# A change to a kernel

A Trainium2 kernel in Tile for eight cores. Each change is traced through the code before it is run; then its result is given, and at the end why.

## The inputs

From the reference program:

~~~python
kernel_name = 'mk_seq_preln_d2_jaxref_r8_9f8cfd'
~~~

The reference program's inputs, by name, type and shape, before any split over the cores:

~~~text
L0_attn_x: bfloat16 [4, 512, 256]
L0_attn_q_kernel: bfloat16 [16, 256, 128]
L0_attn_kv_kernel: bfloat16 [2, 8, 256, 128]
L0_attn_out_kernel: bfloat16 [16, 128, 256]
L0_attn_q_norm_scale: bfloat16 [128]
L0_attn_k_norm_scale: bfloat16 [128]
L0_ffn_gate_w: bfloat16 [16, 256]
L0_ffn_w1: bfloat16 [16, 352, 256]
L0_ffn_w2: bfloat16 [16, 256, 176]
L0_ffn_shared_w1: bfloat16 [704, 256]
L0_ffn_shared_w2: bfloat16 [256, 352]
L1_attn_Wq: bfloat16 [256, 256]
L1_attn_Wk: bfloat16 [256, 256]
L1_attn_Wv: bfloat16 [256, 256]
L1_attn_Wo: bfloat16 [256, 256]
L1_attn_bo: bfloat16 [256]
L1_ffn_w1: bfloat16 [1024, 256]
L1_ffn_b1: bfloat16 [1024]
L1_ffn_w2: bfloat16 [256, 1024]
L1_ffn_b2: bfloat16 [256]
~~~

## The kernel

This version passes the check below. Parts that the changes do not touch are left out, as marked.

~~~python
import math
import ml_dtypes
import numpy as np
from concourse import bass, mybir
from concourse.libnrt import get_dma_mask_from_physical, logical_to_physical_core_id
BF, F16, F32, I32 = mybir.dt.bfloat16, mybir.dt.float16, mybir.dt.float32, mybir.dt.int32
ACT = mybir.ActivationFunctionType
ALU = mybir.AluOpType
AX = mybir.AxisListType
POOL = mybir.EngineType.Pool
# ... lines 11 to 17 stand in the diff
        "L0_attn_x": (("core_a", "core_b"), None, None),
        "L0_attn_q_kernel": ("hbm", None, None),
        "L0_attn_kv_kernel": (None, "hbm", None, None),
        "L0_attn_out_kernel": ("hbm", None, None),
        "L0_ffn_w1": (CORES, None, None),
        "L0_ffn_w2": (CORES, None, None),
# ... lines 24 to 26 left out
def _const_tables():
    bf = ml_dtypes.bfloat16
    ident = np.eye(128, dtype=np.float32)
    blk = np.kron(np.eye(2), np.full((64, 64), 1.0 / 128.0)).astype(np.float32)
    p = np.arange(128)[:, None]
    c = np.arange(128)[None, :]
    masks = np.concatenate([(p <= c), (p > c)], axis=1).astype(np.float32)
# ... lines 34 to 36 left out
    ang = (np.arange(512, dtype=np.float32)[None, :] / ts[:, None]).astype(np.float32)
    cos = np.concatenate([np.cos(ang)] * 2, axis=0)
    sin = np.concatenate([np.sin(ang)] * 2, axis=0)
    big = np.concatenate([ident, blk, masks, negm, negm], axis=1).astype(bf)
    big16 = np.concatenate([ident, cos, sin], axis=1).astype(np.float16)
    flat = np.full((8, 3, 128), 16, np.int64)
# ... lines 43 to 53 stand in the diff
        pid=phys % 8,
        routing_id=arm.pa.rid,
        dma_engine_mask=get_dma_mask_from_physical(arm.pa.phys, phys),
    )
def kernel(tc, ins, outs):
# ... lines 59 to 70 stand in the diff
        def T(shape, dt, name):
            return cp.tile(shape, dt, name=name)
        sp = st.enter_context(tc.sbuf_pool(name="small", bufs=4))
        p0cm = tc.sbuf_pool(name="l0", bufs=1)
        l0p = p0cm.__enter__()
        def T0(shape, dt, name):
            return l0p.tile(shape, dt, name=name)
# ... lines 78 to 93 stand in the diff
        big = T([128, 1024], BF, "big")
        S.dma_start(out=big[:], in_=big_d[:, :])
        ident, blk, masks = big[:, 0:128], big[:, 128:256], big[:, 256:512]
        negm2 = big[:, 512:1024].rearrange("p (a b) -> p a b", a=2)
        wq = T0([128, 8, 2, 128], BF, "wq")
        SY.dma_start(out=wq[:], in_=ins["L0_attn_q_kernel"].rearrange("n (p k) h -> p n k h", k=2))
        wv = T0([128, 4, 2, 128], BF, "wv")
        SY.dma_start(out=wv[:], in_=kvd[1].rearrange("n (p k) h -> p n k h", k=2))
# ... lines 102 to 108 left out
        SY.dma_start(out=nat1[96:128, :, 2, :], in_=sw1[bass.ds(pid * 32, 32)])
# ... lines 110 to 116 left out
        SY.dma_start(out=nat2[:, :, 352:384], in_=sw2[:, :, bass.ds(pid * 32, 32)])
        f1n = T0([128, 256], BF, "f1n")
        SY.dma_start(out=f1n[:], in_=ins["L1_ffn_w1"])
        f2n = T0([128, 2, 128], BF, "f2n")
        SY.dma_start(out=f2n[:], in_=ins["L1_ffn_w2"].rearrange("(k p) f -> p k f", p=128))
        natc = T0([128, 2, 256], BF, "natc")
        SY.dma_start(out=natc[0:96], in_=sw1[256:352])
        natc2 = T0([128, 2, 96], BF, "natc2")
        SY.dma_start(out=natc2[:], in_=sw2[:, :, 256:352])
        gwn = T0([16, 256], BF, "gwn")
        SY.dma_start(out=gwn[:], in_=ins["L0_ffn_gate_w"])
        wo = T0([128, 8, 256], BF, "wo")
        SY.dma_start(out=wo[:], in_=ins["L0_attn_out_kernel"].rearrange("n h d -> h n d"))
        xown = T([128, 2, 256], BF, "xown")
        SY.dma_start(out=xown[:], in_=xd[bass.ds(half * 256, 256)].rearrange("(t p) d -> p t d", p=128))
        l1w = T([128, 4, 2, 256], BF, "l1w")
        for i, nm in enumerate(("L1_attn_Wq", "L1_attn_Wk", "L1_attn_Wv")):
            SY.dma_start(out=l1w[:, i], in_=ins[nm].rearrange("(p k) c -> p k c", k=2))
        SY.dma_start(out=l1w[:, 3], in_=ins["L1_attn_Wo"].rearrange("(k p) c -> p k c", p=128))
        sel = T([128, 25 * 128], BF, "sel")
# ... lines 137 to 142 stand in the diff
        G.memset(epst[:, 0:1], 1e-5)
# ... lines 144 to 172 stand in the diff
        w2c = T([128, 256], BF, "w2c")
        gT = T([128, 2, 16], BF, "gT")
        xnT = T0([128, 2, 512], F16, "xnT")
# ... lines 176 to 190 stand in the diff
            dT = dstT.rearrange("p k (t c) -> p k t c", c=128)
            for t0 in range(0, ntile, step):
                mv = sp.tile([128, step, 2], F32, name="mv", tag=f"mv{step}")
                for t in range(step):
                    bs = sp.tile([128, 6], F32, name="bs")
# ... lines 196 to 203 stand in the diff
                for t in range(step):
                    for k in range(2):
                        P.transpose(pt[:, k, t, :], dst[:, t0 + t, k::2], ident16)
                V.tensor_copy(dT[:, :, t0 : t0 + step, :], pt[:])
        def unsafe_flag(rcp, n, psum, tag, bufs=1):
            ok = sp.tile([128, n], F32, name="ok", tag=f"ok{n}")
            V.tensor_scalar(ok[:], rcp, SUM_HI, None, op0=ALU.is_le)
            cnt = sp.tile([128, 1], F32, name="cnt")
            V.scalar_tensor_tensor(ok[:], rcp, SUM_LO, ok[:], op0=ALU.is_ge, op1=ALU.mult)
            V.tensor_reduce(cnt[:], ok[:], axis=AX.X, op=ALU.add)
            ps = psum.tile([1, 1], F32, name="flg", tag=tag, bufs=bufs)
            P.matmul(ps[:], lhsT=cnt[:], rhs=onesf[:, 0:1], start=True, stop=True)
            fl = sp.tile([1, 1], I32, name="fl")
            V.tensor_scalar(fl[:], ps[:], 128.0 * n - 0.5, None, op0=ALU.is_lt)
            return nc.values_load(fl[:], min_val=0, max_val=1)
        with tc.psum_pool(name="ps0", bufs=1, reuse_waits="tile") as ps0, tc.sbuf_pool(name="w0", bufs=2, reuse_waits="tile") as wp:
# ... lines 220 to 281 stand in the diff
                    for k in range(2):
                        blocks.append(nat1[:, g, j, k::2])
            for j in range(3):
# ... lines 285 to 377 stand in the diff
                kf = kT[:].rearrange("p g s t -> p (g s t)")
                qf = qT[:].rearrange("p n s t -> p (n s t)")
                vf = va[:].rearrange("p j g h -> p j (g h)")
                ef = enc[:].rearrange("p t n h -> p t (n h)")
                with tc.For_i(0, 2, 1) as kp:
                    kk = xn[:].rearrange("p t d -> p (t d)").rearrange("p (s t) -> p s t", s=2)
                    V.tensor_copy(kk.rearrange("p s t -> p (s t)"), kf[:, bass.ds(kp * 1024, 1024)])
                    with tc.For_i(0, 2, 1) as h:
                        qq = xin[:].bitcast(F16).rearrange("p t d -> p (t d)").rearrange("p (s t) -> p s t", s=2)
                        V.tensor_copy(qq.rearrange("p s t -> p (s t)"), qf[:, bass.ds(kp * 2048 + h * 1024, 1024)])
                        for i in range(2):
                            b = slice(64 * i, 64 * i + 64)
                            for t in range(4):
                                js = [j for j in (t - 1, t) if j >= 0]
                                n_ = len(js)
# ... lines 393 to 405 stand in the diff
                                V.tensor_reduce(mx[:], sm[:, 0:n_, :], axis=AX.XY, op=ALU.max, negate=True)
                                pb = wp.tile([128, 2, 128], BF, name="pb", bufs=1)
# ... lines 408 to 414 stand in the diff
                                    P.matmul(o[:], lhsT=pj[:], rhs=vf[:, j, bass.ds(kp * 258 + 129 * i, 129)], start=c == 0, stop=c == n_ - 1)
# ... lines 416 to 432 stand in the diff
            with tc.collective(replica_groups=ALL, shared_outs=[dst[:]], sems=1, stream=stream) as cc:
                (recv,) = cc.sems
                for arm in tc.SwitchCoreId(n=128, engines=[POOL]):
                    rank = arm.logical % 8
# ... lines 437 to 453 stand in the diff
                    P.matmul(lg[:, t, :], lhsT=xmT[:, k, 128 * t : 128 * t + 128], rhs=gT[:, k, :], start=k == 0, stop=k == 1)
            comb = T([128, 2, 17], BF, "comb")
# ... lines 456 to 475 stand in the diff
            y = [pt([128, 256], F32, f"y{t}") for t in range(2)]
            for i in range(25):
                r, j = divmod(i, 3)
                n = 128 if i < 24 else 96
                gu = pt([128, 2, 256], F32, "gu", 3)
                for g in range(2):
                    for k in range(2):
                        if i < 24:
                            c0 = ((j * 2 + g) * 2 + k) * 128
                            w = every[:, r, c0 : c0 + 128]
                        else:
                            w = wc[:, g, k, :]
                        P.matmul(gu[0:n, g, :], lhsT=w, rhs=xmT[:, k, :], start=k == 0, stop=k == 1)
# ... lines 489 to 497 stand in the diff
                V.tensor_tensor(ac[0:n], cb[0:n], hh[0:n], op=ALU.mult)
                w2 = every[:, r, 1536 + 256 * j : 1792 + 256 * j] if i < 24 else w2c[0:96, :]
                for t in range(2):
                    P.matmul(y[t][:], lhsT=ac[0:n, 128 * t : 128 * t + 128], rhs=w2, start=i == 0, stop=i == 24)
            act_table(SET_LN_EXP)
            for t in range(2):
                V.tensor_tensor(x2[:, t, :], x1[:, t, :], y[t][:], op=ALU.add)
# ... lines 505 to 517 stand in the diff
            xl = T([128, 2, 256], F16, "xl")
            with tc.high_priority():
                layer_norm(x2, 2, xl, ps2, ("o0", "o1"), xlT[:])
            pair_exchange(xpT, lambda rank: xlT[:], "x1")
            q1T = T2([128, 4, 256], F16, "q1T")
# ... lines 523 to 527 left out
            def project(i, h, src, dst, copy):
                ps = pj_bank()
# ... lines 530 to 667 left out
        with tc.collective(replica_groups=ALL, shared_outs=[gath[:]], sems=1, stream="out") as cc:
            (recv,) = cc.sems
            for arm in tc.SwitchCoreId(n=128, engines=[POOL]):
                rank = arm.logical % 8
                if rank:
                    cc.remote_dma(gath[:, rank], outb[:], remote_sem=recv, **_peer(arm, 0))
                else:
                    cc.wait_entry_barrier(synchronizes=[])
# ... lines 676 to 680 left out
                    cc.wait_inc(recv, total, acquire=[gath[:]])
        od = outs[0].rearrange("b t d -> (b t) d").rearrange("(r t p) d -> p r t d", p=128, t=2)
        S.dma_start(out=od[:, 0], in_=outb[:])
        SY.dma_start(out=od[:, 1:8], in_=gath[:, 1:8])
~~~

## The check

Each version is built for the chip and then run in the instruction-level simulator with its race detector on. The run must end, and the outputs must be finite and agree with the reference within bounds. A version can fail by a data race, a semaphore race, a deadlock, NaN or inf, wrong values, a read of memory that it has not written, or a refusal by the build. The simulator fills memory that was never written with NaN and refuses most reads of bytes that still belong to an earlier tile. Tile gives a tile its slot at its first write; tiles of one tag take their slots in the order in which the code first writes them, while other ready work may be reordered; a deadlock over slots is found when the kernel is built. The race detector takes semaphore waits and drains, with what follows from them, as order. Queue order serves between TensorE's matmuls and transposes, except in the row-tile case below; on another engine it does not order a compute instruction's write after an earlier compute instruction's read, whatever the distance. It also counts as data races, when nothing orders them, two engines on one PSUM bank and 32-partition quadrant, reads included; two matmuls from different row tiles of one tiling mode into one bank and quadrant; and two Pool instructions in which different Q7 cores both read or both write the same 16 partitions, the cores being counted from each operand's start partition. A wait on an engine's compute instruction covers its earlier compute instructions. Most reads of SBUF or PSUM bytes last written under another tensor's name are refused, padding included.

## Change 1, to the kernel above

~~~diff
--- before.py
+++ after.py
@@ -11,7 +11,7 @@
 ALL = [list(range(8))]
 CORES = ("core_a", "core_b", "hbm")
 ATTN_SCALE = 0.08838834764831845
-SET_EXP, SET_LN_EXP, SET_GELU = 0, 6, 10
+SET_EXP, SET_LN_EXP, SET_GELU, SET_SILU = 0, 6, 10, 18
 SUM_LO, SUM_HI = 1e-30, 1e30
 def input_shard_spec():
     return {
@@ -43,11 +43,11 @@
     for r in range(8):
         f = np.arange(352)
         flat[r].reshape(-1)[:352] = 2 * r + f // 176
-    sel = np.zeros((17, 25, 128), np.float32)
+    sel = np.zeros((128, 25, 128), np.float32)
     for k, row in enumerate(flat.reshape(24, 128)):
         sel[row, k, np.arange(128)] = 1.0
     sel[16, 24, :] = 1.0
-    return big, big16, sel.reshape(17, 25 * 128).astype(bf)
+    return big, big16, sel.reshape(128, 25 * 128).astype(bf)
 def _peer(arm, rank):
     phys = logical_to_physical_core_id(arm.logical - arm.logical % 8 + rank)
     return dict(
@@ -59,12 +59,15 @@
     nc = tc.nc
     ins = {k: v[:] for k, v in ins.items()}
     V, S, G, P, SY = nc.vector, nc.scalar, nc.gpsimd, nc.tensor, nc.sync
-    pid = nc.partition_id()
+    with tc.high_priority():
+        pid = nc.sync.partition_id()
+        vhalf = nc.vector.partition_id() % 2
     half = pid % 2
     big_np, big16_np, sel_np = _const_tables()
     big_d = nc.inline_tensor(big_np, name="ktab")
     big16_d = nc.inline_tensor(big16_np, name="ktab16")
     sel_d = nc.inline_tensor(sel_np, name="ksel")
+    zero_d = nc.inline_tensor(np.zeros((128, 2048), sel_np.dtype), name="kzero")
     import contextlib
     with contextlib.ExitStack() as st:
         cp = st.enter_context(tc.sbuf_pool(name="consts", bufs=1))
@@ -78,16 +81,18 @@
         def act_table(set_id):
             ld = mybir.InstLoadActFuncSet(name=nc.get_next_instruction_name(), act_func_set_id=set_id, ins=[], outs=[])
             return tc.keep_in_program_order(S.add_instruction(ld))
-        act_table(SET_LN_EXP)
         xin = T0([128, 4, 256], BF, "xin")
         xd = ins["L0_attn_x"].rearrange("b t d -> (b t) d")
-        SY.dma_start(out=xin[:], in_=xd.rearrange("(t p) d -> p t d", p=128))
+        xdt = xd.rearrange("(t p) d -> p t d", p=128)
+        SY.dma_start(out=xin[:, 0:2], in_=xdt[:, 0:2])
+        S.dma_start(out=xin[:, 2:4], in_=xdt[:, 2:4])
         kvd = ins["L0_attn_kv_kernel"]
         wk = T0([128, 4, 2, 128], BF, "wk")
         SY.dma_start(out=wk[:], in_=kvd[0].rearrange("n (p k) h -> p n k h", k=2))
         gq = T0([64, 2, 2], BF, "gq")
         for i, nm in ((1, "L0_attn_k_norm_scale"), (0, "L0_attn_q_norm_scale")):
             S.dma_start(out=gq[:, i, :], in_=ins[nm].rearrange("(s p) -> p s", s=2))
+        act_table(SET_LN_EXP)
         big16 = T([128, 128 + 1024], F16, "big16")
         SY.dma_start(out=big16[:], in_=big16_d[:, :])
         ident16, cosT, sinT = big16[:, 0:128], big16[:, 128:640], big16[:, 640:1152]
@@ -137,6 +142,8 @@
         brow = T([128, 1024], BF, "brow")
         ones1 = T([128, 256], BF, "ones1")
         G.memset(ones1[:], 1.0)
+        econst = T([128, 2, 16], F32, "econst")
+        G.memset(econst[:], math.e)
         onesf = T([128, 128], F32, "onesf")
         G.memset(onesf[:], 1.0)
         epst = T([128, 4], F32, "epst")
@@ -144,29 +151,17 @@
         G.memset(epst[:, 1:2], 1e-6)
         G.memset(epst[:, 2:3], math.log(ATTN_SCALE))
         gqf = T0([128, 2, 3], F32, "gqf")
-        for hb in range(2):
-            V.tensor_copy(gqf[64 * hb : 64 * hb + 64, :, 0:2], gq[:])
-        V.tensor_scalar(gqf[:, :, 2], gqf[:, :, 1], -1.0, None, op0=ALU.mult)
         tabs = T0([128, 2, 4, 512], F16, "tabs")
-        for i in (1, 0):
-            for c, (src, col) in enumerate(((cosT, 0), (cosT, 1), (sinT, 0), (sinT, 2))):
-                if i == 1:
-                    V.tensor_scalar(tabs[:, i, c, :], src, gqf[:, i, col : col + 1], None, op0=ALU.mult)
-                else:
-                    S.activation(tabs[:, i, c, :], src, ACT.Copy, scale=gqf[:, i, col : col + 1])
         wpad = T([128, 2, 2, 16, 32], BF, "wpad")
-        G.memset(wpad[:], 0.0)
-        G.memset(brow[:], 0.0)
-        G.memset(sel[:], 0.0)
-        SY.dma_start(out=sel[0:17, :], in_=sel_d[:, :])
+        SY.dma_start(out=wpad[:].rearrange("p i k n c -> p (i k n c)"), in_=zero_d[:, :])
+        SY.dma_start(out=sel[:], in_=sel_d[:, :])
+        SY.dma_start(out=brow[1:128, :], in_=zero_d[1:128, 0:1024])
         SY.dma_start(out=brow[0:1, :], in_=ins["L1_ffn_b1"].unsqueeze(0))
         bob2 = T([128, 2, 256], BF, "bob2")
         SY.dma_start(out=bob2[:, 0, :], in_=ins["L1_attn_bo"].unsqueeze(0).to_broadcast([128, 256]))
         SY.dma_start(out=bob2[:, 1, :], in_=ins["L1_ffn_b2"].unsqueeze(0).to_broadcast([128, 256]))
         va = T([128, 4, 4, 129], F16, "va")
         G.memset(va[:, :, :, 128:129], 1.0)
-        v1a = T([128, 4, 16, 17], F16, "v1a")
-        G.memset(v1a[:, :, :, 16:17], 1.0)
         every = T([128, 8, 2822], BF, "every")
         slot = T0([128, 2822], BF, "slot")
         wc = T([128, 2, 2, 96], BF, "wc")
@@ -176,15 +171,13 @@
         qT = T0([128, 4, 2, 512], F16, "qT")
         kT = T0([128, 2, 2, 512], F16, "kT")
         rk = T0([128, 16], F32, "rk")
+        send = T([128, 2, 256], F16, "send")
         PT = T0([128, 4, 4, 2, 256], BF, "PT")
         enc = T0([128, 4, 8, 128], F16, "enc")
         rca = T([128, 32], F32, "rca")
-        encT = T0([128, 4, 8, 128], F16, "encT")
-        part = T([128, 4, 256], F16, "part")
         prec = T([128, 2, 256], F16, "prec")
         x1 = T([128, 2, 256], F32, "x1")
         x2 = T([128, 2, 256], F32, "x2")
-        x3 = T([128, 2, 256], F32, "x3")
         xlT = T([128, 2, 256], F16, "xlT")
         xpT = T([128, 2, 256], F16, "xpT")
         def layer_norm(src, ntile, dst, psum, tag, dstT, step=1):
@@ -196,8 +189,7 @@
                     V.bn_stats(bs[:], src[:, t0 + t, :])
                     V.bn_aggr(mv[:, t, :], bs[:])
                 rs = sp.tile([128, step], F32, name="rs", tag=f"rs{step}")
-                S.activation(rs[:], mv[:, :, 1], ACT.Ln, bias=epst[:, 0:1])
-                S.activation(rs[:], rs[:], ACT.Exp, scale=-0.5)
+                G.tensor_scalar(rs[:], mv[:, :, 1], 1e-5, -0.5, op0=ALU.add, op1=ALU.pow)
                 for t in range(step):
                     V.tensor_scalar(dst[:, t0 + t, :], src[:, t0 + t, :], mv[:, t, 0:1], rs[:, t : t + 1], op0=ALU.subtract, op1=ALU.mult)
                 pt = psum.tile([128, 2, step, 128], F16, name="lnT", tag=tag[(t0 // step) % len(tag)])
@@ -220,62 +212,85 @@
             def pt(shape, dt, tag, bufs=1):
                 return ps0.tile(shape, dt, name=tag, tag=tag, bufs=bufs)
             xn = T0([128, 4, 256], F16, "xn")
-            with tc.high_priority():
-                layer_norm(xin, 4, xn, ps0, ("pv0", "pv1"), xnT[:], step=2)
+            mv = T0([128, 4, 2], F32, "mv0")
+            rs = T0([128, 4], F32, "rs0")
             wkr = T0([128, 2, 2, 2, 2, 64], BF, "wkr")
             wqr = T0([128, 4, 2, 2, 2, 64], BF, "wqr")
-            with tc.high_priority():
-                for kp in range(2):
+            partA = T0([128, 4, 256], F16, "partA")
+            fa = T0([128, 2], F32, "fa")
+            tl = {}
+            def first(key, shape, dt, bufs):
+                if key not in tl:
+                    tl[key] = wp.tile(shape, dt, name=key[0], bufs=bufs)
+                return tl[key]
+            def TB(e, i, c):
+                col = (0, 1, 0, 2)[c]
+                src = sinT if c >= 2 else cosT
+                sc_ = gqf[:, i, (0, 1, 0, 2)[c] : (0, 1, 0, 2)[c] + 1]
+                if e is S:
+                    S.activation(tabs[:, i, c, :], src, ACT.Copy, scale=sc_)
+                else:
+                    e.tensor_scalar(tabs[:, i, c, :], src, sc_, None, op0=ALU.mult)
+            def AR(e, n):
+                for s in range(2):
+                    if n < 2:
+                        V.tensor_copy(wkr[:, n, s], wk[:, 2 * n : 2 * n + 2, :, 64 * s : 64 * s + 64].rearrange("p i k c -> p k i c"))
+                    else:
+                        n0 = 4 * ((n - 2) // 2) + n % 2
+                        V.tensor_copy(wqr[:, n - 2, s], wq[:, n0 : n0 + 3 : 2, :, 64 * s : 64 * s + 64].rearrange("p i k c -> p k i c"))
+            def PJ(e, n, s):
+                w = wkr[:, n] if n < 2 else wqr[:, n - 2]
+                if s == 0:
+                    tl["pj", n] = pt([128, 2, 512], F32, "sc", 2)
+                for k in range(2):
+                    P.matmul(tl["pj", n][:, s, :], lhsT=w[:, s, k].rearrange("p i c -> p (i c)"), rhs=xnT[:, k, :], start=k == 0, stop=k == 1)
+            def CP(e, n, s):
+                S.copy(first(("qs", n), [128, 2, 512], F16, 4)[:, s, :], tl["pj", n][:, s, :])
+            def SQ(e, n, s):
+                qs, sq = tl["qs", n][:, s, :], first(("sq", n), [128, 2, 512], BF, 5)[:, s, :]
+                if e is S:
+                    S.activation(sq, qs, ACT.Square)
+                else:
+                    e.tensor_tensor(sq, qs, qs, op=ALU.mult)
+            def rot(n):
+                return (1, kT[:, n]) if n < 2 else (0, qT[:, n - 2])
+            def RU(e, n):
+                gi, dst = rot(n)
+                V.tensor_tensor(dst, tl["qs", n][:], tabs[:, gi, 0:2, :], op=ALU.mult)
+            def RW(e, n):
+                gi, dst = rot(n)
+                for s in range(2):
+                    V.tensor_tensor(first(("w", n), [128, 2, 512], F16, 4)[:, 1 - s, :], tl["qs", n][:, s, :], tabs[:, gi, 2 + s, :], op=ALU.mult)
+            def RA(e, n):
+                gi, dst = rot(n)
+                V.tensor_tensor(dst, dst, tl["w", n][:], op=ALU.add)
+            def SSK(e, n):
+                tl["ssk", n] = pt([128, 8], F32, "a", 4)
+                for j in range(4):
                     for s in range(2):
-                        V.tensor_copy(wkr[:, kp, s], wk[:, 2 * kp : 2 * kp + 2, :, 64 * s : 64 * s + 64].rearrange("p i k c -> p k i c"))
-            def rope_pair(w, gi, dst, pool=True):
-                qs = wp.tile([128, 2, 512], F16, name="qs")
-                sq = wp.tile([128, 2, 512], BF, name="sq")
+                        P.matmul(tl["ssk", n][:, 2 * j : 2 * j + 2], lhsT=tl["sq", n][:, s, 128 * j : 128 * j + 128], rhs=blk[:, 0::64], start=s == 0, stop=s == 1)
+            def RK(e, n):
+                r = rk[:, 8 * n : 8 * n + 8]
+                S.activation(r, tl["ssk", n][:], ACT.Ln, bias=epst[:, 1:2])
+                S.activation(r, r, ACT.Exp, scale=-0.5, bias=epst[:, 2:3])
+            def SS(e, n):
+                tl["ss", n] = pt([128, 512], F32, "a", 4)
                 for s in range(2):
-                    ps = pt([128, 512], F32, "proj", 2)
-                    for k in range(2):
-                        P.matmul(ps[:], lhsT=w[:, s, k].rearrange("p i c -> p (i c)"), rhs=xnT[:, k, :], start=k == 0, stop=k == 1)
-                    S.copy(qs[:, s, :], ps[:])
-                    if pool:
-                        G.tensor_tensor(sq[:, s, :], qs[:, s, :], qs[:, s, :], op=ALU.mult)
-                    else:
-                        S.activation(sq[:, s, :], ps[:], ACT.Square)
-                w_ = wp.tile([128, 2, 512], F16, name="w_")
-                V.tensor_tensor(dst, qs[:], tabs[:, gi, 0:2, :], op=ALU.mult)
-                V.tensor_tensor(w_[:, 0, :], qs[:, 1, :], tabs[:, gi, 3, :], op=ALU.mult)
-                V.tensor_tensor(w_[:, 1, :], qs[:, 0, :], tabs[:, gi, 2, :], op=ALU.mult)
-                V.tensor_tensor(dst, dst, w_[:], op=ALU.add)
-                return sq
-            ssk = pt([128, 16], F32, "pv1")
-            for kp in range(2):
-                sq = rope_pair(wkr[:, kp], 1, kT[:, kp])
-                for j in range(4):
-                    c0 = kp * 8 + j * 2
-                    for s in range(2):
-                        P.matmul(ssk[:, c0 : c0 + 2], lhsT=sq[:, s, 128 * j : 128 * j + 128], rhs=blk[:, 0::64], start=s == 0, stop=s == 1)
-            S.activation(rk[:], ssk[:], ACT.Ln, bias=epst[:, 1:2])
-            S.activation(rk[:], rk[:], ACT.Exp, scale=-0.5, bias=epst[:, 2:3])
-            def q_pair(kp, h):
-                dst = qT[:, 2 * kp + h]
-                for s in range(2):
-                    V.tensor_copy(wqr[:, 2 * kp + h, s], wq[:, 4 * kp + h : 4 * kp + h + 3 : 2, :, 64 * s : 64 * s + 64].rearrange("p i k c -> p k i c"))
-                sq = rope_pair(wqr[:, 2 * kp + h], 0, dst, kp == 0)
-                ss = pt([128, 512], F32, "proj", 2)
-                for s in range(2):
-                    P.matmul(ss[:], lhsT=blk, rhs=sq[:, s, :], start=s == 0, stop=s == 1)
-                ln = wp.tile([128, 512], F32, name="ln", bufs=1)
-                S.activation(ln[:], ss[:], ACT.Ln, bias=epst[:, 1:2])
-                r = wp.tile([128, 512], F16, name="r")
-                S.activation(r[:], ln[:], ACT.Exp, scale=-0.5)
-                V.tensor_tensor(dst, dst, r[:].unsqueeze(1).to_broadcast([128, 2, 512]), op=ALU.mult)
-            q_pair(0, 0)
-            q_pair(0, 1)
-            for j in range(4):
-                ps = pt([128, 512], F32, "proj", 2)
+                    P.matmul(tl["ss", n][:], lhsT=blk, rhs=tl["sq", n][:, s, :], start=s == 0, stop=s == 1)
+            def LN(e, n):
+                S.activation(tl["ss", n][:], tl["ss", n][:], ACT.Ln, bias=epst[:, 1:2])
+            def EX(e, n):
+                tl["r", n] = wp.tile([128, 512], F16, name="r", bufs=2)
+                S.activation(tl["r", n][:], tl["ss", n][:], ACT.Exp, scale=-0.5)
+            def QS(e, n):
+                dst = qT[:, n - 2]
+                V.tensor_tensor(dst, dst, tl["r", n][:].unsqueeze(1).to_broadcast([128, 2, 512]), op=ALU.mult)
+            def VP(e, j):
+                tl["v", j] = pt([128, 512], F32, "a", 4)
                 for k in range(2):
-                    P.matmul(ps[:], lhsT=xnT[:, k, 128 * j : 128 * j + 128], rhs=wv[:, :, k, :], start=k == 0, stop=k == 1)
-                S.copy(va[:, j, :, 0:128], ps[:].rearrange("p (g h) -> p g h", g=4))
-            ntp = [1]
+                    P.matmul(tl["v", j][:], lhsT=xnT[:, k, 128 * j : 128 * j + 128], rhs=wv[:, :, k, :], start=k == 0, stop=k == 1)
+            def VC(e, j):
+                S.copy(va[:, j, :, 0:128], tl["v", j][:].rearrange("p (g h) -> p g h", g=4))
             blocks = []
             for j in range(3):
                 for g in range(2):
@@ -285,93 +300,177 @@
                 for hh in range(2):
                     blocks.append(nat2[:, hh, 128 * j : 128 * j + 128])
             blocks += [f1n[:, 0::2], f1n[:, 1::2], f2n[:, 0, :], f2n[:, 1, :]]
-            for b0 in range(0, 22, 8):
-                bl = blocks[b0 : b0 + 8]
-                tp = pt([128, 8, 128], BF, f"pv{ntp[0] % 2}")
-                ntp[0] += 1
-                for i, b in enumerate(bl):
-                    P.transpose(tp[:, i, :], b, ident)
-                S.copy(slot[:, b0 * 128 : (b0 + len(bl)) * 128], tp[:, 0 : len(bl), :].rearrange("p a b -> p (a b)"))
-            tp = pt([128, 8, 128], BF, f"pv{ntp[0] % 2}")
-            for g in range(2):
+            def WT(e, b):
+                tl["wt", b] = pt([128, 8, 128], BF, "a", 4)
+                for i, blck in enumerate(blocks[8 * b : 8 * b + 8]):
+                    P.transpose(tl["wt", b][:, i, :], blck, ident)
+            def WC(e, b):
+                n = len(blocks[8 * b : 8 * b + 8])
+                S.copy(slot[:, b * 1024 : b * 1024 + n * 128], tl["wt", b][:, 0:n, :].rearrange("p a b -> p (a b)"))
+            def LW(e):
+                tl["lw"] = tp = pt([128, 8, 128], BF, "a", 4)
+                for g in range(2):
+                    for k in range(2):
+                        P.transpose(tp[:, g * 2 + k, 0:96], natc[0:96, g, k::2], ident[0:96, 0:96])
+                for hh in range(2):
+                    P.transpose(tp[0:96, 4 + hh, :], natc2[:, hh, :], ident)
                 for k in range(2):
-                    P.transpose(tp[:, g * 2 + k, 0:96], natc[0:96, g, k::2], ident[0:96, 0:96])
-            for hh in range(2):
-                P.transpose(tp[0:96, 4 + hh, :], natc2[:, hh, :], ident)
-            for k in range(2):
-                P.transpose(tp[:, 6 + k, 0:16], gwn[:, k::2], ident[0:16, 0:16])
-            V.tensor_copy(wc[:].rearrange("p g k c -> p (g k) c"), tp[:, 0:4, 0:96])
-            V.tensor_copy(w2c[0:96, :], tp[0:96, 4:6, :].rearrange("p a b -> p (a b)"))
-            V.tensor_copy(gT[:], tp[:, 6:8, 0:16])
-            fa = T0([128, 2], F32, "fa")
-            V.tensor_reduce(fa[:, 0:1], f1n[:], axis=AX.X, op=ALU.add, apply_absolute_value=True)
-            V.tensor_reduce(fa[:, 1:2], f2n[:], axis=AX.XY, op=ALU.add, apply_absolute_value=True)
-            for c in range(3):
-                term = slot[:, 2816 + 2 * c : 2818 + 2 * c]
-                V.tensor_copy(term, fa[:])
-                if c < 2:
-                    V.tensor_tensor(fa[:], fa[:], term, op=ALU.subtract)
-            with tc.collective(replica_groups=ALL, shared_outs=[every[:]], sems=1) as cc:
-                (recv,) = cc.sems
-                inc = cc.remote_dma_broadcast_einops(every[:], slot[:], remote_sem=recv, repeat="R p f -> S p R f")
-                cc.wait_inc(recv, inc, acquire=[every[:]])
-            npv = [0]
-            def pv(t, g, src):
-                o = pt([128, 2, 129], F32, f"pv{npv[0] % 2}")
-                npv[0] += 1
-                js = [j for j in (t - 1, t) if j >= 0]
-                for h in range(2):
-                    for j in js:
-                        P.matmul(o[:, h, :], lhsT=src(j, h), rhs=va[:, j, g, :], start=j == js[0], stop=j == js[-1])
-                rc = rca[:, t * 8 + 2 * g : t * 8 + 2 * g + 2]
-                V.reciprocal(rc, o[:, :, 128])
-                V.tensor_tensor(enc[:, t, 2 * g : 2 * g + 2, :], o[:, :, 0:128], rc.unsqueeze(2).to_broadcast([128, 2, 128]), op=ALU.mult)
-            partA = T0([128, 4, 256], F16, "partA")
-            def out_half(a):
-                for t in range(4):
-                    et = pt([128, 4, 128], F16, f"pv{t % 2}")
-                    for n in range(4):
-                        P.transpose(et[:, n, :], enc[:, t, 4 * a + n, :], ident16)
-                    (S.copy if t % 2 else V.tensor_copy)(encT[:, t, 4 * a : 4 * a + 4], et[:])
-                    ops = pt([128, 256], F32, "proj", 2)
-                    for n in range(4 * a, 4 * a + 4):
-                        P.matmul(ops[:], lhsT=encT[:, t, n, :], rhs=wo[:, n, :], start=n == 4 * a, stop=n == 4 * a + 3)
-                    if a == 0:
-                        S.copy(partA[:, t, :], ops[:])
-                    else:
-                        V.tensor_tensor(part[:, t, :], partA[:, t, :], ops[:], op=ALU.add)
-            def scores(kp, j):
+                    P.transpose(tp[:, 6 + k, 0:16], gwn[:, k::2], ident[0:16, 0:16])
+            def LC(e):
+                tp = tl["lw"]
+                V.tensor_copy(wc[:].rearrange("p g k c -> p (g k) c"), tp[:, 0:4, 0:96])
+                V.tensor_copy(w2c[0:96, :], tp[0:96, 4:6, :].rearrange("p a b -> p (a b)"))
+                V.tensor_copy(gT[:], tp[:, 6:8, 0:16])
+            def WS(e, c):
+                if c == 0:
+                    V.tensor_reduce(fa[:, 0:1], f1n[:], axis=AX.X, op=ALU.add, apply_absolute_value=True)
+                    V.tensor_reduce(fa[:, 1:2], f2n[:], axis=AX.XY, op=ALU.add, apply_absolute_value=True)
+                    return
+                for c in range(3):
+                    term = slot[:, 2816 + 2 * c : 2818 + 2 * c]
+                    e.tensor_copy(term, fa[:])
+                    if c < 2:
+                        e.tensor_tensor(fa[:], fa[:], term, op=ALU.subtract)
+            def BC(e):
+                with tc.collective(replica_groups=ALL, shared_outs=[every[:]], sems=1) as cc:
+                    (recv,) = cc.sems
+                    inc = cc.remote_dma_broadcast_einops(every[:], slot[:], remote_sem=recv, repeat="R p f -> S p R f")
+                    cc.wait_inc(recv, inc, acquire=[every[:]])
+            def SC(e, kp, j):
                 nq = 256 if j < 3 else 128
-                sc = pt([128, 2, 2, 256], F32, "sc", 2)
+                tl["sc", kp, j] = sc = pt([128, 2, 2, 256], F32, "sc", 2)
                 for h in range(2):
                     for s in range(2):
                         for i in range(2):
                             b = slice(64 * i, 64 * i + 64)
                             P.matmul(sc[:, i, h, 0:nq], lhsT=kT[b, kp, s, 128 * j : 128 * j + 128], rhs=qT[b, 2 * kp + h, s, 128 * j : 128 * j + nq], start=s == 0, stop=s == 1)
-                for i in range(2):
-                    pt_ = PT[:, 2 * kp + i, j, :, 0:nq]
-                    S.activation(pt_, sc[:, i, :, 0:nq], ACT.Exp, scale=rk[:, kp * 8 + j * 2 + i : kp * 8 + j * 2 + i + 1])
-                    (V if kp and i else G).tensor_tensor(pt_, pt_, masks[:, 0:nq].unsqueeze(1).to_broadcast([128, 2, nq]), op=ALU.mult)
-            def weighted0(kp, t):
-                for i in range(2):
-                    pv(t, 2 * kp + i, lambda j, h: PT[:, 2 * kp + i, j, h, (t - j) * 128 : (t - j) * 128 + 128])
-            q_pair(1, 0)
-            scores(0, 0)
-            scores(0, 1)
-            q_pair(1, 1)
-            for t in range(4):
-                weighted0(0, t)
-                if t < 2:
-                    scores(0, t + 2)
+            def XP(e, kp, j, i):
+                nq = 256 if j < 3 else 128
+                S.activation(PT[:, 2 * kp + i, j, :, 0:nq], tl["sc", kp, j][:, i, :, 0:nq], ACT.Exp, scale=rk[:, kp * 8 + j * 2 + i : kp * 8 + j * 2 + i + 1])
+            def MK(e, kp, j, i):
+                nq = 256 if j < 3 else 128
+                pt_ = PT[:, 2 * kp + i, j, :, 0:nq]
+                e.tensor_tensor(pt_, pt_, masks[:, 0:nq].unsqueeze(1).to_broadcast([128, 2, nq]), op=ALU.mult)
+            def PV(e, kp, t, i):
+                g = 2 * kp + i
+                js = [j for j in (t - 1, t) if j >= 0]
+                tl["o", t, g] = o = pt([128, 2, 129], F32, "a", 4)
+                for h in range(2):
+                    for j in js:
+                        P.matmul(o[:, h, :], lhsT=PT[:, g, j, h, (t - j) * 128 : (t - j) * 128 + 128], rhs=va[:, j, g, :], start=j == js[0], stop=j == js[-1])
+            def RC(e, kp, t, i):
+                g = 2 * kp + i
+                V.reciprocal(rca[:, t * 8 + 2 * g : t * 8 + 2 * g + 2], tl["o", t, g][:, :, 128])
+            def EN(e, kp, t, i):
+                g = 2 * kp + i
+                rc = rca[:, t * 8 + 2 * g : t * 8 + 2 * g + 2]
+                V.tensor_tensor(enc[:, t, 2 * g : 2 * g + 2, :], tl["o", t, g][:, :, 0:128], rc.unsqueeze(2).to_broadcast([128, 2, 128]), op=ALU.mult)
+            def ET(e, a, t):
+                tl["et", a, t] = pt([128, 4, 128], F16, "a", 4)
+                for n in range(4):
+                    P.transpose(tl["et", a, t][:, n, :], enc[:, t, 4 * a + n, :], ident16)
+            def EC(e, a, t):
+                (S.copy if e is S else V.tensor_copy)(enc[:, t, 4 * a : 4 * a + 4], tl["et", a, t][:])
+            def OP(e, a, t):
+                if a == 0:
+                    ops = tl["op", t] = pt([128, 256], F32, "a", 4)
+                    ops = ops[:]
                 else:
-                    scores(1, t - 2)
-            scores(1, 2)
-            scores(1, 3)
-            out_half(0)
-            for t in range(4):
-                weighted0(1, t)
-            flag = unsafe_flag(rca[:], 32, ps0, "proj", 2)
-            out_half(1)
+                    if t == 0:
+                        tl["ops"] = pt([128, 4, 256], F32, "sc", 2)
+                    ops = tl["ops"][:, t, :]
+                for n in range(4 * a, 4 * a + 4):
+                    P.matmul(ops, lhsT=enc[:, t, n, :], rhs=wo[:, n, :], start=n == 4 * a, stop=n == 4 * a + 3)
+            def OC(e, t):
+                (S.copy if e is S else V.tensor_copy)(partA[:, t, :], tl["op", t][:])
+            def X0(e):
+                V.tensor_tensor(x1[:], partA[:, bass.ds(vhalf * 2, 2), :], xown[:], op=ALU.add)
+            def FL(e, c):
+                if c == 0:
+                    ok = sp.tile([128, 32], F32, name="ok")
+                    V.tensor_scalar(ok[:], rca[:], SUM_HI, None, op0=ALU.is_le)
+                    tl["cnt"] = sp.tile([128, 1], F32, name="cnt")
+                    V.scalar_tensor_tensor(ok[:], rca[:], SUM_LO, ok[:], op0=ALU.is_ge, op1=ALU.mult)
+                    V.tensor_reduce(tl["cnt"][:], ok[:], axis=AX.X, op=ALU.add)
+                elif c == 1:
+                    tl["fl"] = pt([1, 1], F32, "a", 4)
+                    P.matmul(tl["fl"][:], lhsT=tl["cnt"][:], rhs=onesf[:, 0:1], start=True, stop=True)
+                else:
+                    tl["flag"] = sp.tile([1, 1], I32, name="fl")
+                    V.tensor_scalar(tl["flag"][:], tl["fl"][:], 128.0 * 32 - 0.5, None, op0=ALU.is_lt)
+            def SD(e):
+                V.tensor_tensor(send[:], partA[:, bass.ds((1 - vhalf) * 2, 2), :], tl["ops"][:, bass.ds((1 - vhalf) * 2, 2), :], op=ALU.add)
+            fns = dict(TB=TB, AR=AR, PJ=PJ, CP=CP, SQ=SQ, RU=RU, RW=RW, RA=RA, SSK=SSK, RK=RK, SS=SS, LN=LN, EX=EX, QS=QS, VP=VP, VC=VC, WT=WT)
+            fns.update(WC=WC, LW=LW, LC=LC, WS=WS, BC=BC, SC=SC, XP=XP, MK=MK, PV=PV, RC=RC, EN=EN, ET=ET, EC=EC, OP=OP, OC=OC, X0=X0, FL=FL, SD=SD)
+            order = """
+                TB,0,1:S TB,0,3:V AR,5:V PJ,5,0:P CP,5,0:S SQ,5,0:G TB,1,3:V TB,1,2:V PJ,5,1:P TB,1,0:V VP,3:P
+                AR,0:V CP,5,1:S SQ,5,1:G AR,4:V AR,2:V AR,3:V VC,3:S TB,0,2:V RW,5:V PJ,4,0:P CP,4,0:S
+                SQ,4,0:G PJ,3,0:P CP,3,0:S SQ,3,0:G PJ,4,1:P CP,4,1:S TB,1,1:V TB,0,0:V WS,0:V WS,1:G WT,0:P
+                WC,0:S RW,4:V SQ,4,1:G WT,1:P WC,1:S RU,5:V RA,5:V VP,0:P PJ,3,1:P CP,3,1:S RW,3:V WT,2:P
+                WC,2:S BC:G VP,1:P VC,1:S SS,5:P LN,5:S AR,1:V RU,3:V RU,4:V RA,4:V PJ,2,0:P CP,2,0:S PJ,2,1:P
+                CP,2,1:S SQ,2,1:G RU,2:V RW,2:V RA,2:V PJ,1,0:P CP,1,0:S PJ,1,1:P CP,1,1:S SQ,1,1:G RW,1:V
+                RU,1:V RA,1:V EX,5:S QS,5:V SQ,1,0:S SQ,2,0:G PJ,0,0:P PJ,0,1:P CP,0,1:S CP,0,0:S SQ,0,0:G
+                RW,0:V RU,0:V VC,0:S SSK,1:P RK,1:S SS,4:P LN,4:S EX,4:S QS,4:V VP,2:P SS,2:P LN,2:S EX,2:S
+                QS,2:V SQ,3,1:G SS,3:P LN,3:S EX,3:S RA,3:V QS,3:V SC,1,2:P XP,1,2,0:S XP,1,2,1:S MK,1,2,1:V
+                MK,1,2,0:V SC,1,1:P XP,1,1,0:S MK,1,1,0:V XP,1,1,1:S MK,1,1,1:V SQ,0,1:G SSK,0:P SC,1,0:P
+                XP,1,0,0:S XP,1,0,1:S MK,1,0,1:G MK,1,0,0:V SC,1,3:P XP,1,3,0:S XP,1,3,1:S RA,0:V SC,0,0:P
+                SC,0,1:P VC,2:S PV,1,0,1:P RC,1,0,1:V PV,1,1,1:P PV,1,2,1:P RC,1,2,1:V EN,1,0,1:V RC,1,1,1:V
+                EN,1,1,1:V EN,1,2,1:V RK,0:S XP,0,0,1:S XP,0,0,0:S XP,0,1,0:S MK,0,1,0:V SC,0,2:P XP,0,2,1:S
+                MK,0,0,1:G XP,0,1,1:S PV,1,0,0:P RC,1,0,0:V PV,1,1,0:P RC,1,1,0:V PV,1,2,0:P RC,1,2,0:V
+                PV,0,0,1:P EN,1,1,0:V SC,0,3:P XP,0,3,0:S MK,0,3,0:G XP,0,3,1:S EN,1,2,0:V EN,1,0,0:V ET,1,1:P
+                EC,1,1:S ET,1,0:P EC,1,0:S ET,1,2:P MK,0,2,1:V MK,0,1,1:V RC,0,0,1:V EN,0,0,1:V PV,0,2,1:P
+                PV,0,1,1:P RC,0,1,1:V EN,0,1,1:V MK,0,0,0:G PV,0,0,0:P RC,0,0,0:V XP,0,2,0:S MK,0,2,0:V
+                OP,1,0:P OP,1,1:P RC,0,2,1:V EN,0,2,1:V EN,0,0,0:V MK,1,3,0:V MK,0,3,1:G MK,1,3,1:G EC,1,2:S
+                PV,0,3,1:P RC,0,3,1:V PV,0,1,0:P PV,1,3,1:P ET,0,0:P RC,0,1,0:V EN,0,1,0:V OP,1,2:P EN,0,3,1:V
+                ET,0,1:P PV,1,3,0:P RC,1,3,1:V EN,1,3,1:V PV,0,2,0:P EC,0,1:V RC,1,3,0:V EN,1,3,0:V RC,0,2,0:V
+                EN,0,2,0:V EC,0,0:S OP,0,1:P OC,1:S ET,1,3:P EC,1,3:V PV,0,3,0:P RC,0,3,0:V EN,0,3,0:V FL,0:V
+                ET,0,2:P OP,0,0:P OC,0:S LW:P LC:V ET,0,3:P EC,0,3:V EC,0,2:S OP,0,2:P OP,0,3:P OC,2:V FL,1:P
+                FL,2:V OC,3:S X0:V OP,1,3:P SD:V
+            """.split()
+            with tc.manual_schedule(engines={mybir.EngineType.PE, mybir.EngineType.Activation, mybir.EngineType.DVE, POOL}):
+                def stats(t):
+                    bs = sp.tile([128, 6], F32, name="bs")
+                    V.bn_stats(bs[:], xin[:, t, :])
+                    return bs
+                def rsqrt(t):
+                    G.tensor_scalar(rs[:, t : t + 2], mv[:, t : t + 2, 1], 1e-5, -0.5, op0=ALU.add, op1=ALU.pow)
+                def apply(t):
+                    V.tensor_scalar(xn[:, t, :], xin[:, t, :], mv[:, t, 0:1], rs[:, t : t + 1], op0=ALU.subtract, op1=ALU.mult)
+                def turn(t0):
+                    ps = pt([128, 2, 2, 128], F16, "a", 4)
+                    for t in range(2):
+                        for k in range(2):
+                            P.transpose(ps[:, k, t, :], xn[:, t0 + t, k::2], ident16)
+                    return ps
+                b0, b1 = stats(0), stats(1)
+                V.bn_aggr(mv[:, 0, :], b0[:])
+                V.bn_aggr(mv[:, 1, :], b1[:])
+                b2 = stats(2)
+                rsqrt(0)
+                b3 = stats(3)
+                apply(0)
+                apply(1)
+                V.bn_aggr(mv[:, 2, :], b2[:])
+                V.bn_aggr(mv[:, 3, :], b3[:])
+                for hb in range(2):
+                    V.tensor_copy(gqf[64 * hb : 64 * hb + 64, :, 0:2], gq[:])
+                rsqrt(2)
+                V.tensor_scalar(gqf[:, :, 2], gqf[:, :, 1], -1.0, None, op0=ALU.mult)
+                apply(2)
+                apply(3)
+                AR(V, 0)
+                xt = xnT[:].rearrange("p k (t c) -> p k t c", c=128)
+                V.tensor_copy(xt[:, :, 0:2, :], turn(0)[:])
+                AR(V, 1)
+                V.tensor_copy(xt[:, :, 2:4, :], turn(2)[:])
+                engine = dict(S=S, V=V, G=G, P=P)
+                for task in order:
+                    name, eng = task.split(":")
+                    name, *arg = name.split(",")
+                    if name != "AR" or int(arg[0]) > 1:
+                        fns[name](engine[eng], *map(int, arg))
+                flag = nc.values_load(tl["flag"][:], min_val=0, max_val=1)
+                V.tensor_tensor(x1[:], x1[:], tl["ops"][:, bass.ds(vhalf * 2, 2), :], op=ALU.add)
             with tc.If(flag != 0):
                 identf = T0([128, 128], F32, "identf")
                 V.tensor_copy(identf[:], ident)
@@ -393,13 +492,13 @@
                                 sm = wp.tile([128, 2, 128], F32, name="sm", bufs=1)
                                 for c, j in enumerate(js):
                                     m0 = (t - j) * 128
-                                    sc = pt([128, 128], F32, "pv0")
+                                    sc = pt([128, 128], F32, "a", 4)
                                     for s in range(2):
                                         P.matmul(sc[:], lhsT=kk[b, s, 128 * j : 128 * j + 128], rhs=qq[b, s, 128 * t : 128 * t + 128], start=s == 0, stop=s == 1)
                                     ssb = wp.tile([128, 128], F32, name="ssb", bufs=1)
                                     V.scalar_tensor_tensor(ssb[:], sc[:], rk[:, bass.ds(kp * 8 + (j * 2 + i), 1)], masks[:, m0 : m0 + 128], op0=ALU.mult, op1=ALU.mult)
                                     V.tensor_tensor(ssb[:], ssb[:], negm2[:, 0, m0 : m0 + 128], op=ALU.add)
-                                    st_ = pt([128, 128], F32, "pv1")
+                                    st_ = pt([128, 128], F32, "a", 4)
                                     P.transpose(st_[:], ssb[:], identf[:])
                                     V.tensor_copy(sm[:, c, :], st_[:])
                                 mx = sp.tile([128, 1], F32, name="mx")
@@ -408,7 +507,7 @@
                                 S.activation(pb[:, 0:n_, :], sm[:, 0:n_, :], ACT.Exp, bias=mx[:])
                                 o = pt([128, 129], F32, "sc", 2)
                                 for c, j in enumerate(js):
-                                    st_ = pt([128, 128], BF, "proj", 2)
+                                    st_ = pt([128, 128], BF, "a", 4)
                                     P.transpose(st_[:], pb[:, c, :], ident)
                                     pj = wp.tile([128, 128], BF, name="pj", bufs=1)
                                     V.tensor_copy(pj[:], st_[:])
@@ -416,17 +515,22 @@
                                 rr = sp.tile([128, 1], F32, name="rr")
                                 V.reciprocal(rr[:], o[:, 128:129])
                                 V.tensor_scalar(ef[:, t, bass.ds(kp * 512 + h * 128 + 256 * i, 128)], o[:, 0:128], rr[:], None, op0=ALU.mult)
+                part = wq[:, 0:4].bitcast(F16).rearrange("p n k h -> p n (k h)")
+                encs = wk[:].bitcast(F16).rearrange("p n k h -> p (n k) h")
                 eff = enc[:].rearrange("p t n h -> p (t n h)")
-                pf = part[:].rearrange("p t d -> p (t d)")
+                pf = part.rearrange("p t d -> p (t d)")
                 with tc.For_i(0, 4, 1) as t:
-                    et = pt([128, 8, 128], F16, "proj", 2)
+                    et = pt([128, 8, 128], F16, "a", 4)
                     for n in range(8):
                         P.transpose(et[:, n, :], eff[:, bass.ds(t * 1024 + 128 * n, 128)], ident16)
-                    V.tensor_copy(encT[:, 0], et[:])
-                    ops = pt([128, 256], F32, "pv0")
+                    V.tensor_copy(encs, et[:])
+                    ops = pt([128, 256], F32, "a", 4)
                     for n in range(8):
-                        P.matmul(ops[:], lhsT=encT[:, 0, n, :], rhs=wo[:, n, :], start=n == 0, stop=n == 7)
+                        P.matmul(ops[:], lhsT=encs[:, n, :], rhs=wo[:, n, :], start=n == 0, stop=n == 7)
                     V.tensor_copy(pf[:, bass.ds(t * 256, 256)], ops[:])
+                po = part.rearrange("p t d -> p (t d)")
+                V.tensor_copy(send[:].rearrange("p t d -> p (t d)"), po[:, bass.ds((1 - vhalf) * 512, 512)])
+                V.tensor_tensor(x1[:], part[:, bass.ds(vhalf * 2, 2), :], xown[:], op=ALU.add)
         for i in range(2):
             G.tensor_copy(wpad[:, i, :, :, 0:16], l1w[:, i].rearrange("p k (n c) -> p k n c", c=16))
         def pair_exchange(dst, src_of, stream):
@@ -437,17 +541,17 @@
                     to = _peer(arm, rank ^ 1)
                     cc.remote_dma(dst[:], src_of(rank), remote_sem=recv, **to)
                     cc.wait_inc(recv, bin(to["dma_engine_mask"]).count("1"), acquire=[dst[:]])
-        pair_exchange(prec, lambda rank: part[:, 2 * (1 - rank % 2) : 2 * (1 - rank % 2) + 2, :], "x0")
-        V.tensor_tensor(x1[:], part[:, bass.ds(half * 2, 2), :], xown[:], op=ALU.add)
-        for t in range(2):
-            V.tensor_tensor(x1[:, t, :], x1[:, t, :], prec[:, t, :], op=ALU.add)
+        pair_exchange(prec, lambda rank: send[:], "x0")
         p0cm.__exit__(None, None, None)
         with tc.psum_pool(name="ps1", bufs=1, reuse_waits="tile") as ps1, tc.sbuf_pool(name="w1", bufs=3, reuse_waits="tile") as wp:
             def pt(shape, dt, tag, bufs=1):
                 return ps1.tile(shape, dt, name=tag, tag=tag, bufs=bufs)
             xm = T([128, 2, 256], F16, "xm")
             xmT = T([128, 2, 256], F16, "xmT")
-            layer_norm(x1, 2, xm, ps1, ("misc",), xmT[:])
+            for t in range(2):
+                V.tensor_tensor(x1[:, t, :], x1[:, t, :], prec[:, t, :], op=ALU.add)
+            layer_norm(x1, 2, xm, ps1, ("misc", "y0"), xmT[:])
+            act_table(SET_SILU)
             lg = pt([128, 2, 16], F32, "misc")
             for t in range(2):
                 for k in range(2):
@@ -456,20 +560,20 @@
             G.memset(comb[:, :, 16:17], 1.0)
             combT = T([128, 256], BF, "combT")
             G.memset(combT[:], 0.0)
+            lgs = T([128, 2, 16], F32, "lgs")
+            V.tensor_copy(lgs[:], lg[:])
+            m8 = T([128, 2, 8], F32, "m8")
+            ex = T([128, 2, 16], F32, "ex")
+            sm = T([128, 2], F32, "esum")
             for t in range(2):
-                lgs = sp.tile([128, 16], F32, name="lgs")
-                V.tensor_copy(lgs[:], lg[:, t, :])
-                m8 = sp.tile([128, 8], F32, name="m8")
-                V.max(m8[:], lgs[:])
-                nm = sp.tile([128, 1], F32, name="nm")
-                V.tensor_scalar(nm[:], m8[:, 0:1], -1.0, None, op0=ALU.mult)
-                ex = sp.tile([128, 16], F32, name="ex")
-                S.activation(ex[:], lgs[:], ACT.Exp, bias=nm[:])
-                sm = sp.tile([128, 1], F32, name="esum")
-                V.tensor_reduce(sm[:], ex[:], axis=AX.X, op=ALU.add)
-                V.reciprocal(sm[:], sm[:])
-                V.scalar_tensor_tensor(ex[:], lgs[:], m8[:, 5:6], ex[:], op0=ALU.is_ge, op1=ALU.mult)
-                V.tensor_scalar(comb[:, t, 0:16], ex[:], sm[:], None, op0=ALU.mult)
+                V.max(m8[:, t, :], lgs[:, t, :])
+            V.tensor_tensor(ex[:], lgs[:], m8[:, :, 0:1].to_broadcast([128, 2, 16]), op=ALU.subtract)
+            G.scalar_tensor_tensor(ex[:], econst[:], 1.0, ex[:], op0=ALU.mult, op1=ALU.pow)
+            V.tensor_reduce(sm[:], ex[:], axis=AX.X, op=ALU.add)
+            V.reciprocal(sm[:], sm[:])
+            for t in range(2):
+                V.scalar_tensor_tensor(ex[:, t, :], lgs[:, t, :], m8[:, t, 5:6], ex[:, t, :], op0=ALU.is_ge, op1=ALU.mult)
+                V.tensor_scalar(comb[:, t, 0:16], ex[:, t, :], sm[:, t : t + 1], None, op0=ALU.mult)
                 ct = pt([17, 128], BF, "misc")
                 P.transpose(ct[:], comb[:, t, :], ident)
                 V.tensor_copy(combT[0:17, 128 * t : 128 * t + 128], ct[:])
@@ -489,9 +593,7 @@
                 cb = pt([128, 256], F32, "cb", 2)
                 P.matmul(cb[0:n], lhsT=sel[:, 128 * i : 128 * i + n], rhs=combT[:], start=True, stop=True)
                 sg = wp.tile([128, 256], BF, name="sg")
-                silu = S.activation(sg[0:n], gu[0:n, 0, :], ACT.Silu)
-                if i == 0:
-                    tc.keep_in_program_order(silu)
+                S.activation(sg[0:n], gu[0:n, 0, :], ACT.Silu)
                 hh = wp.tile([128, 256], BF, name="hh")
                 V.tensor_tensor(hh[0:n], gu[0:n, 1, :], sg[0:n], op=ALU.mult)
                 ac = wp.tile([128, 256], BF, name="ac")
@@ -505,13 +607,16 @@
         p2 = st.enter_context(tc.sbuf_pool(name="l1", bufs=1, reuse_waits="tile"))
         def T2(shape, dt, name):
             return p2.tile(shape, dt, name=name)
+        x3 = T2([128, 2, 256], F32, "x3")
+        x2b = T2([128, 2, 256], F32, "x2b")
+        x3b = T2([128, 2, 256], F32, "x3b")
+        v1a = T2([128, 4, 16, 17], F16, "v1a")
+        G.memset(v1a[:, :, :, 16:17], 1.0)
         fq = T2([128, 2, 8, 256], BF, "fq")
         gath = T2([128, 8, 2, 256], BF, "gath")
         G.memset(gath[:], 0.0)
         fneg = T2([128, 2, 8, 256], BF, "fneg")
         thr = T([128, 2, 2], F32, "thr")
-        x2b = T([128, 2, 256], F32, "x2b")
-        x3b = T([128, 2, 256], F32, "x3b")
         with tc.psum_pool(name="ps2", bufs=1, reuse_waits="tile") as ps2, tc.sbuf_pool(name="w2", bufs=3, reuse_waits="tile") as wp:
             def pt(shape, dt, tag, bufs=1):
                 return ps2.tile(shape, dt, name=tag, tag=tag, bufs=bufs)
~~~

### Trace

1. The diff by hunk.
- `SET_SILU` = 18 is added; the `sel` table grows from 17 to 128 rows.
- `pid` comes from the sync engine, `vhalf` from the vector engine; `zero_d` [128, 2048] is new.
- `xin` arrives in two DMAs; the first `act_table` moves later.
- `econst` is new; the gqf/tabs writes move; memsets of `wpad`, `brow` and `sel` become DMAs.
- `encT` and `part` go, `send` comes; `v1a`, `x3`, `x2b`, `x3b` move to pool `l1`.
- `layer_norm` takes its rsqrt from Pool with `pow`.
- Layer 0 attention becomes an explicit task list under `tc.manual_schedule`, with PSUM tags `a` (4 bufs) and `sc` (2), and SBUF tags `qs` 4, `sq` 5, `w` 4, `r` 2.
- The fallback under `tc.If` uses views of `wq` and `wk`; the exchange sends `send`.
- The router softmax covers both tiles at once, with `pow` on Pool.

2. Tables. `wpad` holds 2*2*16*32 = 2048 bf16 elements, the width of `zero_d`, whose dtype is that of `sel_np` (bf16). `brow` gets rows 1..127 from zeros and row 0 from `L1_ffn_b1`. `sel` is written whole, and rows 17..127 are zero in the new array. Against them stand the zeros of `G.memset(combT[:], 0.0)`. Nothing is left unwritten.

3. Core ids. Is an index used on an engine that lacks its register? The printed uses of `pid` and `half` are `SY.dma_start` (nat1, nat2, xown). `vhalf` appears only in `V.tensor_tensor` and `V.tensor_copy`. The old `V` use of `half` is removed. Left-out lines 530 to 667 cannot be checked.

4. PSUM space in ps0. `a` is at most 2 KiB per partition, one bank, times 4; `sc` is 2*512*4 = 4 KiB, two banks, times 2. That is 4 + 4 = 8 banks. The fallback uses the same two tags with tiles that are no larger. It fits exactly.

5. Can the slots deadlock? Manual order fixes PE, ACT, DVE and Pool, so it is enough that a new tile is not first written before, in program order, the last access of the tile that holds its slot. Tag `sc`, in order: PJ 5, 4, 3, 2, 1, 0, then SC 1,2; 1,1; 1,0; 1,3; 0,0; 0,1; 0,2; 0,3; then `ops`. `PJ,3,0` follows `CP,5,1`; `PJ,2,0` follows `CP,4,1`; `PJ,0,0` follows `CP,2,1`. `SC,0,2` needs tile SC 0,0, whose `XP,0,0,0:S` precedes it. `SC,0,3` needs SC 0,1, finished by `XP,0,1,1:S`. `OP,1,0` allocates `ops` and needs a slot of `sc`: SC 0,3, whose second read is `XP,0,3,1:S`, is done earlier. No cycle on `sc`.

6. Tag `a`, numbered by first write: 1, 2 the two `turn` tiles; 3 VP3; 4 WT0; 5 WT1; 6 VP0; 7 WT2; 8 VP1; 9 SS5; 10 SSK1; 11 SS4; 12 VP2; 13 SS2; 14 SS3; 15 SSK0; 16 PV 1,0,1. The late readers are the danger. Tile 10 needs one slot free: `WC,2:S` and `VC,1:S` come before `SSK,1`. Tile 13 needs one slot free: `EX,5` and `VC,0:S` are earlier. Tile 16 needs one slot free: `EX,2` and `EX,3` are earlier. Tile 19 (PV 1,0,0) needs one slot free: `RK,0:S` precedes it.

7. The rest of `a`: 20, 21 PV 1,1,0 and 1,2,0; 22 PV 0,0,1; 23 to 25 ET 1,1; 1,0; 1,2. Tile 23 needs one slot free: `EN,1,1,0` is earlier. Tile 26 (PV 0,2,1) needs one slot free: `EC,1,1:S` and `EN,0,0,1` before. Tile 29 (PV 0,3,1) needs one slot free: `EN,0,1,1` and `EC,1,2:S` before. Tile 33 (ET 0,1) needs one slot free: `EN,0,1,0` and `EN,0,3,1` before. 34, 35 and 36 (OP 0,1) need one slot each: `EN,0,3,1`, `EN,1,3,1` and `EC,0,0` come before them in turn. 43 (OP 0,2) needs one slot free: `OC,0:S` and `LC:V` before. 45 (FL) needs one slot free: `EC,0,3:V` and `EC,0,2:S` are earlier. All close.

8. SBUF rings. `qs` is first written for n = 5, 4, 3, 2, 1, 0. The fifth (n=1) needs n=5, done after `RU,5`; the sixth (n=0) needs n=4, whose `SQ,4,1`, `RW,4`, `RU,4` all come earlier. `sq` n=0 needs n=5, read last by `SS,5`. `w` n=1 needs n=5 (`RA,5`), n=0 needs n=4 (`RA,4`). `r` is consumed by QS each time before two more EX. In the manual region `bs` has four tiles and four bufs. No cycle.

9. Is a value read before its task writes it? `RW,5` needs tabs 0,2 and 0,3: both TB tasks precede. `SS,3` needs `SQ,3,1:G`, directly before. `SC,1,2` needs `QS,4`, `QS,5` and `RA,1`: earlier. `SC,0,0` needs `RA,0`, `QS,2`, `QS,3`: earlier. `PV,0,3,1` needs masks 0,2,1 and 0,3,1: present. `PV,1,3,1` needs `MK,1,3,1:G`: present. `BC` follows WC 0, 1, 2 and `WS,1`, so all 2822 columns of `slot` are written. All sixteen RC precede `FL,0`. `X0` follows OC 0 to 3; `SD` follows `OP,1,3`.

10. In-place `enc`. `ET` reads enc[t, 4a..4a+3] into PSUM and `EC` writes the same bytes back transposed. Is any EN of that group later than its EC? EN 1,1,0 and 1,1,1 precede `ET,1,1`; EN 1,3,1 and 1,3,0 precede `ET,1,3`; EN 0,3,0 precedes `ET,0,3`. The fallback rewrites all eight heads for each t before reading `eff`. It closes.

11. Banks. In SC, i=0 and i=1 are different row tiles, and `sc[:, i, ...]` puts each in its own 2 KiB bank. `ops` puts t=0,1 and t=2,3 in two banks, with accumulation groups one after another; by the Trainium skill's PSUM page a start clears bits, not data, so a finished group survives. V reads `ops` only after `OP,1,3`. Pool tasks (SQ, MK, WS, rsqrt) name SBUF operands only, as that page requires.

12. Exchange. `send` holds half 1-vhalf and `x1` half vhalf, as the old slices did. On the fallback both are overwritten from `part`, [128,4,256] in `wq[:, 0:4]`, whose last reader is AR. `send` lives in `consts`, so leaving pool l0 does not free it.

13. Space. Pool w0 goes from qs+sq+w_ 12 KiB, ln 2, r 2 to 8+10+8+2 KiB, about +12 KiB. Gone are encT 8 KiB, part 2, x3 2, x2b and x3b 4, v1a 2.1. Small tiles and `send` add about 1.5 KiB. The first phase does not grow.

14. Router. `econst*1.0` to the power lgs-max is exp; sums are taken before the mask, as before; `m8[:, t, 5:6]` is unchanged. `lnT` under `y0` is 512 bytes and drained before `y`. ps1 stays misc 1 + y 2 + gu 3 + cb 2 = 8 banks. Whether Pool takes `pow` and `scalar_tensor_tensor` the Trainium skill does not say; the operands are fp32 in SBUF.

15. Activation set. May the later `SET_LN_EXP` load slip before a Silu? The Trainium skill's ScalarE page says the back end puts a load before an activation that needs one. The old code shows no explicit Silu load in the printed lines. What remains is cost, plus the unseen number 18.

16. Weighing. The riskiest new access is the slot reuse of tag `a` under fixed order. The remaining doubt is the build's acceptance of Pool `pow`. No fault was found; the forecast is a pass.

Verdict before the run: it passes the check (chance of passing: 83 in 100).

### Result

The version was refused by the build.

~~~text
AssertionError: tensor_scalar on nc.gpsimd: op0=add and op1=pow must each be one of bypass, add, subtract, mult, max, min, is_equal, is_gt, is_ge, is_le, is_lt, the Pool engine's TENSOR_SCALAR op set (neuron-cc: NCC_IXCG966 "Instruction engine check failed (Pool)"; a bit-vector op pair is a Vector-engine-only form there, NCC_IBIR766). not_equal and the bit-vector ops run on nc.vector.tensor_scalar; divide, pow, mod and abs_max on neither engine's tensor_scalar
~~~

## Trying a fix

The message refuses a `tensor_scalar` on `nc.gpsimd` with `op0=add` and `op1=pow`: `pow` is outside the Pool set, and neither engine's `tensor_scalar` takes it. The change wrote that pair in `rsqrt`, first reached at `rsqrt(0)`, and in `layer_norm`, called later. Moving the line to `V` would be refused too. Steps 14 and 16 only doubted this. The router has the same slip in another form: `G.scalar_tensor_tensor` with `op1=ALU.pow`, likely refused as well. A repair can supply (var + 1e-5)^-0.5 and e^x without `pow`. ScalarE does so with Ln and Exp, as the earlier `layer_norm` did. Because the router's Exp then runs on ScalarE, `act_table(SET_SILU)` must follow it, and `econst` has no reader left.

~~~diff
--- before.py
+++ after.py
@@ -143,6 +143,4 @@
         ones1 = T([128, 256], BF, "ones1")
         G.memset(ones1[:], 1.0)
-        econst = T([128, 2, 16], F32, "econst")
-        G.memset(econst[:], math.e)
         onesf = T([128, 128], F32, "onesf")
         G.memset(onesf[:], 1.0)
@@ -190,5 +188,6 @@
                     V.bn_aggr(mv[:, t, :], bs[:])
                 rs = sp.tile([128, step], F32, name="rs", tag=f"rs{step}")
-                G.tensor_scalar(rs[:], mv[:, :, 1], 1e-5, -0.5, op0=ALU.add, op1=ALU.pow)
+                S.activation(rs[:], mv[:, :, 1], ACT.Ln, bias=epst[:, 0:1])
+                S.activation(rs[:], rs[:], ACT.Exp, scale=-0.5)
                 for t in range(step):
                     V.tensor_scalar(dst[:, t0 + t, :], src[:, t0 + t, :], mv[:, t, 0:1], rs[:, t : t + 1], op0=ALU.subtract, op1=ALU.mult)
@@ -434,5 +433,6 @@
                     return bs
                 def rsqrt(t):
-                    G.tensor_scalar(rs[:, t : t + 2], mv[:, t : t + 2, 1], 1e-5, -0.5, op0=ALU.add, op1=ALU.pow)
+                    S.activation(rs[:, t : t + 2], mv[:, t : t + 2, 1], ACT.Ln, bias=epst[:, 0:1])
+                    S.activation(rs[:, t : t + 2], rs[:, t : t + 2], ACT.Exp, scale=-0.5)
                 def apply(t):
                     V.tensor_scalar(xn[:, t, :], xin[:, t, :], mv[:, t, 0:1], rs[:, t : t + 1], op0=ALU.subtract, op1=ALU.mult)
@@ -552,5 +552,4 @@
                 V.tensor_tensor(x1[:, t, :], x1[:, t, :], prec[:, t, :], op=ALU.add)
             layer_norm(x1, 2, xm, ps1, ("misc", "y0"), xmT[:])
-            act_table(SET_SILU)
             lg = pt([128, 2, 16], F32, "misc")
             for t in range(2):
@@ -569,5 +568,6 @@
                 V.max(m8[:, t, :], lgs[:, t, :])
             V.tensor_tensor(ex[:], lgs[:], m8[:, :, 0:1].to_broadcast([128, 2, 16]), op=ALU.subtract)
-            G.scalar_tensor_tensor(ex[:], econst[:], 1.0, ex[:], op0=ALU.mult, op1=ALU.pow)
+            S.activation(ex[:], ex[:], ACT.Exp)
+            act_table(SET_SILU)
             V.tensor_reduce(sm[:], ex[:], axis=AX.X, op=ALU.add)
             V.reciprocal(sm[:], sm[:])
~~~

No `pow` remains in the printed code. `rsqrt` sits at the same places in the manual order, so both `apply` pairs still follow their `rs`, and no tile or bank is added; dropping `econst` frees 128 bytes per partition. The Ln and Exp calls precede the Silu load. What remains is whatever the early refusal hid: set number 18, the dynamic `vhalf` slices, SBUF space and the long fixed task order. A pass is somewhat more likely than not. Chance of passing: 66 in 100.

The patched version passed the check.

The run confirms that with no `pow` left the build accepts the version and the check passes; it was not run on a chip. The patch cures the fault for the check, giving up Pool's part in the rsqrt and the router's Exp. No run tested the router hunk alone. "must follow it" was not shown, and "The Ln and Exp calls precede the Silu load" is false of `layer_norm(x2, 2, xl, ...)`, which follows `act_table(SET_LN_EXP)`.

## Why change 1 failed

The deciding rule comes from the message: both ops of a Pool `tensor_scalar` must lie in the set it lists, whatever the operands' dtype and memory. Before the change these values came from `S.activation` with `ACT.Ln` and `ACT.Exp`, so no such instruction was built. The assertion fires while the instruction is being built, before the simulator runs. Whether the router's `scalar_tensor_tensor` would have been refused alone was not run.

On a chip. The build refuses this version, so no program exists and nothing reaches a chip.

The trace in hindsight. Step 14 stopped short at the deciding question: it checked that the operands are fp32 in SBUF and left open whether Pool takes `pow`, in the router line only. `rsqrt` got just step 11's remark on SBUF operands, and the line in `layer_norm` only its mention in step 1. The false step is step 16's conclusion, "No fault was found; the forecast is a pass": it named the build's acceptance of Pool `pow` as the remaining doubt and passed over it. The printed diff showed three Pool instructions with `pow`, replacing Ln/Exp or Exp on ScalarE; a new op on a new engine was the open risk, and step 16 ranked slot reuse above it.

Step 13 holds on its own figures: `sq` at 5 bufs of 2 KiB is 10 KiB, and old qs+sq+w_ 12 KiB, ln 2, r 2 make 16 against 28, so pool w0 grows by 12 KiB; with about 1.5 KiB for `send` and the small tiles, that stays below the roughly 18 KiB listed as gone. The patched version passed with the slot order of steps 5 to 8 unchanged.

To carry over. When a change moves arithmetic onto Pool, check each new op against the set allowed for that instruction form, not only operand dtype and memory: here `pow` was refused in `tensor_scalar`, and the version with Ln and Exp on ScalarE in its place passed the check.
